# A change to a kernel

A Trainium2 kernel in raw Bass. Each change is traced through the code before it is run; then its result is given, and at the end why.

## The inputs

From the reference program:

~~~python
kernel_name = 'mk_gnn_resnorm_d4_gnn_r32_29bca6'
~~~

The reference program's inputs, by name, type and shape:

~~~text
x: float32 [3125, 128]
src: int32 [100000]
dst: int32 [100000]
edge_attr_32: float32 [100000, 32]
edge_attr_64: float32 [100000, 64]
edge_weight: float32 [100000]
L0_gnn_msg_w1: float32 [320, 128]
L0_gnn_msg_b1: float32 [128]
L0_gnn_ln1_g: float32 [128]
L0_gnn_ln1_b: float32 [128]
L0_gnn_msg_w2: float32 [128, 128]
L0_gnn_msg_b2: float32 [128]
L0_gnn_upd_w1: float32 [256, 128]
L0_gnn_upd_b1: float32 [128]
L0_gnn_ln2_g: float32 [128]
L0_gnn_ln2_b: float32 [128]
L0_gnn_upd_w2: float32 [128, 128]
L0_gnn_upd_b2: float32 [128]
L1_gnn_beta: float32 [1]
L1_gnn_eps: float32 [1]
L2_gnn_W1: float32 [160, 256]
L2_gnn_b1: float32 [256]
L2_gnn_g1: float32 [256]
L2_gnn_be1: float32 [256]
L2_gnn_W2: float32 [256, 128]
L2_gnn_b2: float32 [128]
L2_gnn_Wu: float32 [256, 128]
L2_gnn_bu: float32 [128]
L2_gnn_gu: float32 [128]
L2_gnn_beu: float32 [128]
L3_gnn_W: float32 [128, 256]
L3_gnn_b: float32 [128]
~~~

## The kernel

This version passes the check below. Parts that the changes do not touch are left out, as marked.

~~~python
import concourse.bass as bass
from concourse import mybir
from contextlib import ExitStack
P = 128
N = 3125
NBLK = 25
NPAD = NBLK * P
DUMMY = NPAD - 1
E = 100000
NCH = 784
EP = NCH * P
CB = 4
NBAT = NCH // CB
NG = NBAT // 2
GE = 2 * CB * P
# ... lines 16 to 23 stand in the diff
EPS = 1e-5
F32 = mybir.dt.float32
BF16 = mybir.dt.bfloat16
I32 = mybir.dt.int32
ALU = mybir.AluOpType
ACT = mybir.ActivationFunctionType
AX = mybir.AxisListType.X
class Queues:
    def __init__(self, nc, ctx, prefix="s_"):
        self.nc, self.ctx = nc, ctx
        self.q = {n: [] for n in ("pe", "dve", "act", "pool", "sp")}
        self.seen = {n: {} for n in self.q}
# ... lines 36 to 43 left out
    def wait(self, eng, after):
        for tok in after:
            if tok is None:
                continue
            if isinstance(tok, list):
                self.wait(eng, tok)
                continue
            name, v = tok
            if self.seen[eng].get(name, 0) < v:
                self.seen[eng][name] = v
                s = self.sems[name]
                self.q[eng].append(lambda e, s=s, v=v: e.wait_ge(s, v))
    def op(self, eng, fn, *after):
        self.wait(eng, after)
        name = self.own[eng]
        self.count[name] += 1
        s = self.sems[name]
        self.q[eng].append(lambda e: fn(e).then_inc(s, 1))
        return (name, self.count[name])
    def dma(self, eng, name, fn, *after):
        self.wait(eng, after)
        self.count[name] += 16
        s = self.sems[name]
        self.q[eng].append(lambda e: fn(e).then_inc(s, 16))
        return (name, self.count[name])
    def dma_either(self, eng, name, cond, yes, no, *after):
        self.wait(eng, after)
# ... lines 71 to 79 left out
    def branch(self, other, cond):
        for eng, q in self.q.items():
            def go(e, eng=eng, sub=list(other.q[eng])):
                with e.If(cond(eng)):
                    for f in sub:
                        f(e)
            q.append(go)
    def barrier(self):
        toks = [(n, c) for n, c in self.count.items() if c]
        for eng in self.q:
            self.wait(eng, toks)
class Arena:
    def __init__(self, t, words):
        self.t, self.words, self.at = t, words, 0
    def reset(self):
        self.at = 0
    def get(self, *shape, dt=F32):
        n = 1
        for s in shape:
            n *= s
        w = n if dt != BF16 else (n + 1) // 2
        w = (w + 7) // 8 * 8
        assert self.at + w <= self.words, (self.at, w)
        v = self.t[:, self.at:self.at + w]
        self.at += w
        if dt != F32:
            v = v.bitcast(dt)
        v = v[:, 0:n]
        if len(shape) == 2:
            v = v.rearrange("p (a b) -> p a b", b=shape[1])
        if len(shape) == 3:
            v = v.rearrange("p (a b c) -> p a b c", b=shape[1], c=shape[2])
        return v
def build(nc, A, out):
    with ExitStack() as ctx:
        Q = Queues(nc, ctx)
        op, dma = Q.op, Q.dma
        def sb(name, shape, dt=F32):
            return ctx.enter_context(nc.sbuf_tensor(name, [P] + shape, dt))
        def dram(name, shape, dt=F32):
            return nc.dram_tensor(name, shape, dt).ap()
        AW = 40400
        arena = Arena(sb("arena", [AW]), AW)
        PS = ctx.enter_context(nc.psum_tensor("PS", [P, 4096], F32))
        def bank(i, n=512):
            return PS[:, 512 * i:512 * i + n]
        ident = sb("ident", [P])
        ltri = sb("ltri", [P])
        iotaf = sb("iotaf", [P])
        pcol = sb("pcol", [1])
        nodeid = sb("nodeid", [NBLK])
        onesF = sb("onesF", [P])
        xn = sb("xn", [NBLK, P])
        srcF = sb("srcF", [NCH])
        srcI = sb("srcI", [NCH], I32)
        dstF = sb("dstF", [NCH])
        loF = sb("loF", [NCH])
        hiF = sb("hiF", [NCH])
        idxG = sb("idxG", [NCH], I32)
        wcol = sb("wcol", [NG])
        d0I = sb("d0I", [NG], I32)
        flag = sb("flag", [2], I32)
        eF = sb("eF", [NCH])
        beta = sb("beta", [1])
        epsc = sb("epsc", [1])
        endI = sb("endI", [NBLK], I32)
        deg = sb("deg", [NBLK])
        has = sb("has", [NBLK])
        Mx = sb("Mx", [NBLK])
        Sx = sb("Sx", [NBLK])
        small = sb("small", [16, NBLK])
        W1ab = sb("W1ab", [2 * P])
        We = sb("We", [2 * P])
        cols = sb("cols", [8])
        wA = sb("wA", [2 * P])
        wB = sb("wB", [2 * P])
# ... lines 156 to 161 stand in the diff
        sF = dram("sF", (EP,))
# ... lines 163 to 169 stand in the diff
        Rs = dram("Rs", (EP, 99))
        eTs = dram("eTs", (96, EP))
        srt = dram("srt", (3, EP + 1))
        S32 = dram("S32", (P, EP), BF16)
        T0 = dram("T0", (NPAD, 2 * P))
        T1 = dram("T1", (NPAD, XW))
        T2 = dram("T2", (NPAD, 2 * P))
        T3 = dram("T3", (NPAD, P))
        tabs = [dram(f"tab{k}", (TR, XW)) for k in range(KT)]
        H0 = dram("H0", (EP, P))
        H1 = dram("H1", (EP, P))
        H2 = dram("H2", (EP, 2 * P))
        H3 = dram("H3", (EP, P))
        s_ld = Q.sem("s_ld")
        s_st = Q.sem("s_st")
        s_init = Q.sem("s_init")
        s_g = Q.sem("s_g")
        def row(v, n):
            return v.rearrange("(a n) -> a n", a=1).to_broadcast([P, n])
        state = {"last": None}
        def step(eng, fn):
            state["last"] = op(eng, fn, state["last"])
            return state["last"]
        def load(fns, eng="sp", sem=s_ld):
            for fn in fns:
                tok = dma(eng, sem, fn, state["last"])
            state["last"] = [state["last"], tok]
            return tok
        op("pool", lambda e: e.memset(ident[:, :], 0.0))
        op("pool", lambda e: e.memset(ltri[:, :], 1.0))
        op("pool", lambda e: e.memset(onesF[:, :], 1.0))
        op("pool", lambda e: e.iota(iotaf[:, :], [[1, P]], base=0, channel_multiplier=0,
                                    allow_small_or_imprecise_dtypes=True))
        op("pool", lambda e: e.iota(pcol[:, :], [[0, 1]], base=NPAD, channel_multiplier=1,
                                    allow_small_or_imprecise_dtypes=True))
        a = op("pool", lambda e: e.iota(nodeid[:, :], [[P, NBLK]], base=0, channel_multiplier=1,
# ... lines 206 to 208 left out
        a = op("pool", lambda e: e.affine_select(out=ltri[:, :], in_=ltri[:, :], compare_op=ALU.is_gt, fill=0.0,
                                                 base=0, pattern=[[-1, P]], channel_multiplier=1), a)
        state["last"] = a
# ... lines 212 to 217 left out
        PN = PS[:, 0:NPAD].rearrange("p (b f) -> p b f", f=P)
        def center(w, n, parts, c):
# ... lines 220 to 222 left out
            step("dve", lambda e: e.tensor_scalar(w, w, small[0:parts, 7, c:c + 1], None, ALU.subtract))
# ... lines 224 to 230 left out
        def product(pairs):
            def go(e):
                for b in range(NBLK):
                    for i, (t, w) in enumerate(pairs):
# ... lines 235 to 237 left out
        def table(xT, w, width, T, big, bias=None):
            for b0 in range(0, NBLK, 13):
                nb_ = min(13, NBLK - b0)
                def go(e, b0=b0, nb_=nb_):
                    for b in range(nb_):
                        ins = e.matmul(PS[:, b * width:(b + 1) * width], xT[:, b0 + b, :], w, start=True, stop=True)
                    return ins
                step("pe", go)
                if bias is None:
                    step("act", lambda e, b0=b0, nb_=nb_: e.activation(
                        flat(big)[:, b0 * width:(b0 + nb_) * width], PS[:, 0:nb_ * width], ACT.Copy))
                else:
                    step("dve", lambda e, b0=b0, nb_=nb_: e.tensor_tensor(
                        big[:, b0:b0 + nb_, :], PS[:, 0:nb_ * width].rearrange("p (b f) -> p b f", f=width),
                        bc(bias, nb_), ALU.add))
            load([lambda e: e.dma_start(T.rearrange("(b p) d -> p b d", p=P), big)])
# ... lines 254 to 270 left out
        def rstd_of(v, rs, n):
            step("dve", lambda e: e.tensor_scalar(v, v, 1.0 / n, EPS, ALU.mult, ALU.add))
            state["last"] = rsqrt(v, rs, small[:, 14, :], small[:, 15, :], state["last"])
# ... lines 274 to 280 left out
        def ln_plain(y, sq):
            step("dve", lambda e: e.tensor_reduce(small[:, 8, :], y, AX, ALU.add))
            step("dve", lambda e: e.tensor_scalar(small[:, 8, :], small[:, 8, :], 1.0 / P, None, ALU.mult))
            step("dve", lambda e: e.tensor_tensor(y, y, bf(small[:, 8, :]), ALU.subtract))
# ... lines 285 to 288 left out
        def gather_ends(H, w, dst):
            load([lambda e, b=b: e.indirect_dma_start(
                out=dst[:, b, :], out_offset=None, in_=H,
                in_offset=bass.IndirectOffsetOnAxis(ap=endI[:, b:b + 1], axis=0)) for b in range(NBLK)],
                "pool", s_g)
        ring_sems = {}
        def ring(name, n):
            if name not in ring_sems:
                ring_sems[name] = [Q.sem(f"{name}{i}") for i in range(n)]
            return ring_sems[name]
        def gather(sems, b, T, idx, dst, *after):
            s = sems[b % len(sems)]
            for c in range(CB):
                tok = dma("pool", s, lambda e, c=c: e.indirect_dma_start(
                    out=dst[:, c, :], out_offset=None, in_=T,
                    in_offset=bass.IndirectOffsetOnAxis(ap=idx[:, CB * b + c:CB * b + c + 1], axis=0)), *after)
            return tok
        def pipeline(stages):
            last = max(lag for lag, _ in stages)
            for i in range(NBAT + last):
# ... lines 309 to 316 left out
        o_sem, tab_sem = ring("so", 3), ring("tb", KT)
# ... lines 318 to 323 left out
        def grow(v, g):
            return row(v[g * GE:(g + 1) * GE], GE)
# ... lines 326 to 334 left out
        def backend2(b, nh, psB, s, Ob, H):
# ... lines 336 to 344 left out
            put("so", b, dma("sp", o_sem[b % 3], lambda e: e.dma_start(
                H[b * CB * P:(b + 1) * CB * P, :].rearrange("(c p) f -> p c f", p=P), Ob[b % 3]), g0("O", b)))
        def rows_load(b, rowsR, R, n=4):
            if b % 2 == 0:
                g = b // 2
                put("kR", g, dma("sp", k_sem[g % n], lambda e: e.dma_start(rowsR[g % n], grow(R, g)),
# ... lines 351 to 354 left out
        def sort_by_destination(dI, dFt, sFt, wI, dPf):
            L = Queues(nc, ctx, "f_")
            s_l, s_k, s_r = L.sem("f_l"), L.sem("f_k"), L.sem("f_r")
            for eng in Q.q:
                Q.wait(eng, [state["last"]])
                Q.q[eng].append(lambda e, eng=eng: unsorted.update(
                    {eng: e.value_load(flag[0:1, 1:2], min_val=0, max_val=EP)}))
# ... lines 362 to 377 left out
            l = L.dma("sp", s_l, lambda e: e.dma_start(keyR.rearrange("(p j) -> p j", j=NCH), keyI), l)
            col = keyI.bitcast(F32)
            loop_sem = L.sem("f_loop")
            for w in range(8):
                k = L.dma("sp", s_k, lambda e, w=w: e.dma_start(
                    keys.bitcast(I32), row(keyR[w * KW:(w + 1) * KW], KW)), l, z)
                L.wait("dve", [k])
                def count(e, w=w):
                    s = L.sems[loop_sem]
                    with e.Fori(0, NCH) as j:
                        e.tensor_scalar(jk, keys, col[:, bass.ds(j, 1)], 0.0, ALU.is_lt, ALU.add,
                                        accum_out=rk[:, bass.ds(j, 1)]).then_inc(s, 1)
# ... lines 390 to 393 left out
                L.wait("dve", [z])
# ... lines 395 to 400 left out
            L.barrier()
# ... lines 402 to 404 left out
            with nc.allow_non_contiguous_dma(reason="edge features beside each other"):
                for q in range(NCH // J):
                    j0, r = q * J, R[q % 2]
                    a = L.dma("sp", rl[q % 2][0], lambda e, r=r, j0=j0: e.dma_start(
                        r[:, :, 0:64], A["ea64"].rearrange("(p j) f -> p j f", j=NCH)[:, j0:j0 + J, :]), done.get(q - 2))
                    b = L.dma("sp", rl[q % 2][1], lambda e, r=r, j0=j0: e.dma_start(
                        r[:, :, 64:96], A["ea32"].rearrange("(p j) f -> p j f", j=NCH)[:, j0:j0 + J, :]), done.get(q - 2))
                    def lists(e, r=r, j0=j0):
                        e.tensor_copy(r[:, :, 96], dFt[:, j0:j0 + J])
                        e.tensor_copy(r[:, :, 97], sFt[:, j0:j0 + J])
                        return e.tensor_copy(r[:, :, 98], wI[:, j0:j0 + J])
                    c = L.op("dve", lists, done.get(q - 2))
                    for j in range(J):
                        done[q] = L.dma("pool", rs[q % 2], lambda e, r=r, j=j, j0=j0: e.indirect_dma_start(
                            out=Rs, out_offset=bass.IndirectOffsetOnAxis(ap=rankI[:, j0 + j:j0 + j + 1], axis=0),
                            in_=r[:, j, :], in_offset=None), a, b, c)
            L.barrier()
            ws = [L.sem(f"f_w{i}") for i in range(2)]
            done, ld = {}, {}
            L.dma("sp", s_l, lambda e: e.dma_start(srt[0:1, 0:1], neg1[0:1, :]))
            for q in range(NCH // J):
                r, o = R[q % 2], O[q % 2]
                a = L.dma("sp", rl[q % 2][0], lambda e, r=r, q=q: e.dma_start(
                    r, Rs[q * J * P:(q + 1) * J * P, :].rearrange("(j p) f -> p j f", p=P)), ld.get(q - 2))
                def tr(e, r=r):
                    for j in range(J):
                        ins = e.transpose(PS[0:FW, j * P:(j + 1) * P], r[:, j, :], ident[:, :])
                    return ins
                ld[q] = t = L.op("pe", tr, a, done.get(q - 1))
                c = L.op("dve", lambda e, o=o: e.tensor_copy(o[0:FW, :], PS[0:FW, 0:J * P]), t, done.get(q - 2))
                L.dma("sp", ws[q % 2], lambda e, o=o, q=q: e.dma_start(
                    eTs[:, q * J * P:(q + 1) * J * P], o[0:96, :]), c)
                done[q] = L.dma("sp", ws[q % 2], lambda e, o=o, q=q: e.dma_start(
                    srt[:, 1 + q * J * P:1 + (q + 1) * J * P], o[96:99, :]), c)
            L.barrier()
            for i, (t, o) in enumerate(((dFt, 1), (sFt, 1), (wI, 1), (dPf, 0))):
                L.dma("sp", s_r, lambda e, i=i, t=t, o=o: e.dma_start(
                    t, srt[i % 3, o:o + EP].rearrange("(p j) -> p j", j=NCH)))
            L.barrier()
            Q.branch(L, lambda eng: unsorted[eng] > 0)
        def edge_features(n0, n, t, c0):
            src = A["ea64T"] if n == 64 else A["ea32T"]
            return (lambda: unsorted["sp"] > 0,
# ... lines 448 to 453 stand in the diff
            sI = arena.get(NCH, dt=I32)
            wI = arena.get(NCH)
            dFt = arena.get(NCH)
            sFt = arena.get(NCH)
            kt = arena.get(NCH)
            kb = arena.get(NCH, dt=BF16)
            nb = arena.get(NCH, dt=BF16)
            load([
                lambda e: e.dma_start(dI, A["dst"][1:EP + 1].rearrange("(p j) -> p j", j=NCH)),
                lambda e: e.dma_start(dP, A["dst"][0:EP].rearrange("(p j) -> p j", j=NCH)),
# ... lines 464 to 469 stand in the diff
            def floats(e):
                e.tensor_copy(dFt, dI)
                e.tensor_copy(sFt, sI)
                return e.tensor_copy(dPf, dP)
            step("dve", floats)
            step("dve", lambda e: e.tensor_tensor(kt, dPf, dFt, ALU.is_gt))
            step("dve", lambda e: e.tensor_reduce(small[:, 0, 0:1], kt, AX, ALU.add))
            step("pe", lambda e: e.matmul(PS[:, 0:1], onesF[:, :], small[:, 0, 0:1], start=True, stop=True))
            step("dve", lambda e: e.tensor_copy(flag[:, 1:2], PS[:, 0:1]))
# ... lines 479 to 518 stand in the diff
                        o = 1024 * i + 112 * t + (64 if t >= 4 else 0)
                        ins = e.transpose(PS[:, o:o + 112], rows[0:112, i, t, :], ident[0:112, 0:112])
                return ins
            step("pe", tr_lists)
            def ev_lists(e):
                for i, d in enumerate((srcF, dstF, eF)):
                    e.tensor_copy(d[:, 0:448], PS[:, 1024 * i:1024 * i + 448])
                    e.tensor_copy(d[:, 448:784], PS[:, 1024 * i + 512:1024 * i + 848])
                    if i == 0:
                        e.tensor_copy(srcI[:, 0:448], PS[:, 0:448])
# ... lines 529 to 576 stand in the diff
            step("dve", windows)
            step("dve", lambda e: e.tensor_scalar(out_w, rel, float(P), None, ALU.is_ge))
            fl = out_w.rearrange("p g c -> p (g c)")
            def outside(e):
                e.tensor_reduce(small[:, 13, 0:1], fl, AX, ALU.add)
                return e.scalar_tensor_tensor(out=rel.rearrange("p g c -> p (g c)"), in0=dstF[:, :],
                                              scalar=-float(DUMMY), in1=fl, op0=ALU.add, op1=ALU.mult)
# ... lines 584 to 616 stand in the diff
            NR = 7
            Gs = [arena.get(CB, 2 * P) for _ in range(NR)]
            eT = [arena.get(GE) for _ in range(3)]
            sR = [arena.get(GE) for _ in range(3)]
            wR = [arena.get(GE) for _ in range(3)]
            dR = [arena.get(GE) for _ in range(3)]
            kR = [arena.get(GE, dt=BF16) for _ in range(4)]
            Tw = [arena.get(2 * P) for _ in range(4)]
            OT = [arena.get(CB * P) for _ in range(2)]
            r1 = [arena.get(CB * P) for _ in range(2)]
            r2 = [arena.get(CB, P) for _ in range(2)]
            s1 = [arena.get(CB * P) for _ in range(2)]
# ... lines 629 to 634 left out
            X2 = [arena.get(CB, XW) for _ in range(3)]
# ... lines 636 to 645 left out
            sg = [arena.get(C2) for _ in range(4)]
            OL = arena.get(C2, P)
            OH = arena.get(C2, NBLK)
            fst = arena.get(C2)
            RH = arena.get(C2, 2, NBLK)
            DM = [arena.get(C2 + 1, NBLK) for _ in range(2)]
            DS = [arena.get(C2 + 1, NBLK) for _ in range(2)]
            DX = arena.get(C2 + 1, NBLK)
            op("dve", lambda e: e.memset(DM[0][:, C2, :], -BIG))
            op("dve", lambda e: e.memset(DS[0][:, C2, :], 0.0))
            for x2 in X2:
                op("dve", lambda e, x2=x2: e.memset(x2[:, :, P:XW], 0.0))
# ... lines 658 to 663 stand in the diff
            psC = PS[:, 0:1024]
            def L0_rows(b):
                if b % 2 == 0:
                    g = b // 2
                    put("eT", g, Q.dma_either("sp", e_sem[g % 3], *edge_features(0, 64, eT[g % 3][0:64, :], g * GE),
                                              g0("C", b - 5)))
                    put("sR", g, dma("sp", s_sem[g % 3], lambda e: e.dma_start(sR[g % 3], grow(sF, g)), g0("S1", b - 5)))
                    put("wR", g, dma("sp", w_sem[g % 3], lambda e: e.dma_start(wR[g % 3], grow(wF, g)), g0("S", b - 5)))
                    put("dR", g, dma("sp", d_sem[g % 3], lambda e: e.dma_start(dR[g % 3], grow(dF, g)), g0("OT", b - 5)))
                    put("kR", g, dma("sp", k_sem[g % 4], lambda e: e.dma_start(kR[g % 4], grow(keepR, g)),
                                     g0("scan", b - 7)))
                    def window(e):
                        v = e.value_load(d0I[0:1, g:g + 1], min_val=0, max_val=NPAD - 1)
                        return e.dma_start(Tw[g % 4], T0b[bass.ds(v, P), :])
                    put("Tw", g, dma("sp", t_sem[g % 4], window, g0("C", b - 7)))
            def L0_gather(b):
                put("gs", b, gather(gs_sem[0:NR], b, T0, srcI, Gs[b % NR], g0("T", b - NR)))
            def L0_outside(b):
                seen = dict(Q.seen["pool"])
                got = g0("gs", b)
                x = gx_sem[0]
                def go(e):
                    with e.If(out_of_window["v"] > 0):
                        e.wait_ge(Q.sems[got[0]], got[1])
                        for c in range(CB):
                            e.indirect_dma_start(
                                out=Gs[b % NR][:, c, :], out_offset=None, in_=T0b[:, :],
                                in_offset=bass.IndirectOffsetOnAxis(ap=idxG[:, CB * b + c:CB * b + c + 1], axis=0),
                                compute_op=ALU.add).then_inc(Q.sems[x], 16)
                        e.wait_ge(Q.sems[x], 16 * CB * (b + 1))
                Q.q["pool"].append(go)
                assert seen == Q.seen["pool"]
# ... lines 696 to 701 left out
            def L0_C(b):
                g, h0 = b // 2, b % 2 * CB * P
                def C(e):
                    for c in range(CB):
                        e.matmul(psC[:, c * 2 * P:(c + 1) * 2 * P], eT[g % 3][0:65, h0 + c * P:h0 + (c + 1) * P],
                                 We[0:65, :], start=True, stop=False)
# ... lines 708 to 721 left out
            def L0_V(b):
                def V(e):
                    for c in range(CB):
                        ins = e.activation(Vm[b % 2][:, c, :], Sm[b % 6][:, c, :], ACT.Copy, bias=-MASK, scale=MASK,
                                           accum_out=cn[b % 8][:, c:c + 1])
                    return ins
                put("V", b, op("act", V, g0("S1", b), g0("ex", b - 2), g0("X", b - 8)))
            def L0_S2(b):
# ... lines 730 to 743 left out
                for k in range(max(len(steps), len(mine))):
                    if k < len(steps):
                        tok = op("dve", steps[k], tok or rs_after(b - 1))
                    if k < len(mine):
                        last = op("dve", mine[k], *after)
                put("S", b, last)
# ... lines 750 to 753 left out
                def S3(e):
                    e.tensor_scalar(mm[b % 4], mg[g % 4][:, o:o + CB], -1.0, None, ALU.mult)
                    return e.scalar_tensor_tensor(out=mF[b % 2], in0=cb[g % 4][:, o:o + CB], scalar=float(EP),
                                                  in1=srcF[:, sl], op0=ALU.mult, op1=ALU.add)
                put("S3", b, op("dve", S3, g0("S", b), g0("ex", b - 4), g0("S4", b - 2)))
            def L0_S4(b):
                put("S4", b, op("dve", lambda e: e.tensor_scalar(iA[b % 10], mF[b % 2], pcol[:, 0:1], None, ALU.min),
                                g0("S3", b), g0("sc", b - 10)))
            def L0_sq(b):
                g, o, t = b // 2, b % 2 * CB, Gs[b % NR]
                def sq(e):
                    for c in range(CB):
                        for hh in range(2):
                            i = 2 * (o + c) + hh
                            ins = e.activation(ja[:, 2 * c + hh, :], t[:, c, hh * P:(hh + 1) * P], ACT.Square,
                                               accum_out=var[g % 3][:, i:i + 1])
                    return ins
                put("sq", b, op("act", sq, g0("t", b), g0("rs", 2 * g - 5), g0("sq", b - 1)))
            def L0_ex(b):
                g, o = b // 2, b % 2 * CB
                def ex(e):
                    for c in range(CB):
                        ins = e.activation(Vm[b % 2][:, c, :], Vm[b % 2][:, c, :], ACT.Exp,
                                           bias=mm[b % 4][:, c:c + 1], accum_out=sg[g % 4][:, o + c:o + c + 1])
# ... lines 778 to 794 left out
            def L0_A(b):
# ... lines 796 to 799 left out
                def onehot(e):
                    e.tensor_tensor(OL, bc(iotaf[:, :], C2), bf(loF[:, sl]), ALU.is_equal)
                    e.tensor_tensor(OH, bc(iotaf[:, 0:NBLK], C2), bf(hiF[:, sl], NBLK), ALU.is_equal)
# ... lines 803 to 819 left out
            def L0_dm(b):
# ... lines 821 to 830 left out
                put("df", b, op("dve", lambda e: e.tensor_tensor(DX, dm, bc(dmn[:, C2, :], C2 + 1), ALU.subtract),
# ... lines 832 to 859 left out
            def L0_r(b):
                def r(e):
                    e.activation(r1[b % 2], bank(2), ACT.Relu, bias=cols[:, 1:2], scale=cols[:, 0:1])
                    return e.activation(flat(r2[b % 2]), bank(3), ACT.Relu, bias=cols[:, 1:2], scale=cols[:, 0:1])
# ... lines 864 to 878 left out
            def L0_OR(b):
# ... lines 880 to 883 left out
                put("so", b, dma("sp", o_sem[b % 2], lambda e: e.dma_start(
# ... lines 885 to 892 left out
            def L0_X(b):
                def X(e):
                    e.activation(X2[b % 3][:, :, P], cn[b % 8], ACT.Copy, bias=float(P), scale=1.0 / MASK)
                    return e.activation(X2[b % 3][:, :, 0:P], bank(6).rearrange("p (c f) -> p c f", f=P), ACT.Copy)
                put("X", b, op("act", X, g0("SS", b), g0("sc", b - 3)))
            def L0_scatter(b):
                toks = []
                for c in range(CB):
                    k = CB * b + c
                    prev = tk.get(("tab", k - KT))
                    tok = dma("pool", tab_sem[k % KT], lambda e, c=c, k=k: e.indirect_dma_start(
                        out=tabs[k % KT], out_offset=bass.IndirectOffsetOnAxis(ap=iA[b % 10][:, c:c + 1], axis=0),
                        in_=X2[b % 3][:, c, :], in_offset=None, compute_op=ALU.add), g0("X", b), g0("S4", b), prev)
# ... lines 906 to 912 left out
            last = g0("red", NBAT - 1)
            op("dve", lambda e: e.tensor_copy(Mx[:, :], DM[NG % 2][:, C2, :]), last)
            op("dve", lambda e: e.tensor_copy(Sx[:, :], DS[NG % 2][:, C2, :]), last)
        def L0_nodes():
            Q.barrier()
# ... lines 918 to 924 left out
            xT = arena.get(NBLK, P)
# ... lines 926 to 963 left out
        def L1_table():
            Q.barrier()
# ... lines 966 to 982 left out
        def L1_edges():
            Q.barrier()
# ... lines 985 to 997 left out
            def cut_load(b):
                if b % 2 == 0:
                    g = b // 2
                    sl = slice(256 * g, 256 * g + 256)
                    put("eq", g, Q.dma_either("sp", e_sem[g % 2], lambda: unsorted["sp"] > 0,
# ... lines 1003 to 1010 left out
            def cut_r(b):
                if b % 2 == 0:
                    g = b // 2
                    put("r1", g, op("dve", lambda e: e.tensor_tensor(er[g % 2], eq[g % 2], e3[g % 2][:, 0, :],
                                                                     ALU.subtract), g0("c1", g), g0("c3", g - 2)))
# ... lines 1016 to 1020 left out
            def cut_3(b):
                if b % 2 == 0:
                    g = b // 2
                    put("c3", g, op("dve", lambda e: e.tensor_tensor(e3[g % 2][:, 2, :], er[g % 2], e3[g % 2][:, 1, :],
                                                                     ALU.subtract), g0("c2", g)))
            def cut_store(b):
                if b % 2 == 0:
                    g = b // 2
                    sl = slice(256 * g, 256 * g + 256)
                    dma("sp", q_sem[g % 2], lambda e: e.dma_start(cut[:, 0:3, sl], e3[g % 2]), g0("c3", g))
                    put("sS", g, dma("sp", q_sem[g % 2], lambda e: e.dma_start(cut[:, 3, sl], e3[g % 2][:, 0, :]),
                                     g0("c3", g)))
            def L1_load(b):
                put("gs", b, gather(gsem[0:6], b, T1, srcI, G[b % 6], g0("T", b - 6)))
            def L1_front(b):
                put("pm", b, op("dve", lambda e: e.tensor_tensor(pm[b % 4], eF[:, CB * b:CB * b + CB],
                                                                 G[b % 6][:, :, P], ALU.subtract),
# ... lines 1038 to 1046 left out
            pipeline([(0, lambda b: rows_load(b, kR, keepR, 6)), (0, cut_load),
# ... lines 1048 to 1051 left out
        def L1_nodes_L2_table():
            Q.barrier()
            arena.reset()
            state["last"] = None
# ... lines 1056 to 1059 left out
            xT = arena.get(NBLK, P)
            big = arena.get(NBLK, 2 * P)
            gather_ends(H1, P, F)
            step("dve", lambda e: e.tensor_tensor(F, F, bf(has[:, :]), ALU.mult))
# ... lines 1064 to 1067 left out
            W1 = A["L2_gnn_W1"]
            load([lambda e: e.dma_start(W1ab[:, :], W1[0:P, :]),
                  lambda e: e.dma_start(wD[:, :], row(A["L2_gnn_b1"], 2 * P))] +
                 [lambda e, k=k: e.dma_start(wC[32 * k:32 * k + 32, :], W1[P:P + 32, :]) for k in range(4)] +
                 [lambda e, i=i, n=n: e.dma_start(cols[:, 2 * i:2 * i + 2], A[n].rearrange("(h n) -> n h", n=P),
                                                  allow_slow_non_contiguous=True)
                  for i, n in enumerate(("L2_gnn_g1", "L2_gnn_be1"))])
            center(W1ab[:, :], 2 * P, P, 0)
# ... lines 1076 to 1079 left out
            step("dve", lambda e: e.tensor_tensor(wC[:, :], wC[:, :], cut[0], ALU.subtract))
            step("dve", lambda e: e.tensor_copy(cut[1], wC[:, :]))
            step("dve", lambda e: e.tensor_tensor(cut[2], wC[:, :], cut[1], ALU.subtract))
# ... lines 1083 to 1089 left out
            transposed(xn, xT)
            table(xT, W1ab[:, :], 2 * P, T2, big, wD[:, :])
        def L2_edges():
            Q.barrier()
            arena.reset()
# ... lines 1095 to 1106 left out
            def L2_rows(b):
                rows_load(b, kR, keepR, 6)
                if b % 2 == 0:
                    g = b // 2
                    put("eT", g, dma("sp", e_sem[g % 3], lambda e: e.dma_start(eT[g % 3], S32[:, g * GE:(g + 1) * GE]),
                                     g0("C", b - 5)))
            def L2_load(b):
                put("gs", b, gather(gsem, b, T2, srcI, G[b % 10], g0("T", b - 10)))
            psC = PS[:, 0:1024]
# ... lines 1116 to 1127 left out
            def L2_sq(b):
                q, o, t = b // 4, b % 4 * CB, G[b % 10]
                def sq(e):
                    for c in range(CB):
                        ins = e.activation(ja[:, c, :], t[:, c, :], ACT.Square, accum_out=var[q % 3][:, o + c:o + c + 1])
# ... lines 1133 to 1155 left out
            def L2_r(b):
                def r(e):
                    for h in range(2):
                        ins = e.activation(hT[b % 2][:, h, :], bank(2 + h), ACT.Gelu, bias=cols[:, 2 + h:3 + h],
                                           scale=cols[:, h:h + 1])
# ... lines 1161 to 1165 left out
            def L2_back(b):
                backend2(b, 2, PS[:, 2048:3072], s2, Ob, H2)
            pipeline([(0, L2_rows), (3, L2_t), (9, L2_T), (2, L2_front), (9, L2_r), (11, L2_back), (3, L2_sq), (10, L2_scan),
                      (4, L2_rstd), (8, L2_D), (0, L2_load)])
        def L2_nodes_L3_table():
            Q.barrier()
            arena.reset()
            state["last"] = None
# ... lines 1174 to 1177 left out
            xT = arena.get(NBLK, P)
            aT = arena.get(NBLK, P)
            bT = arena.get(NBLK, P)
            load([lambda e: e.dma_start(wA[:, 0:P], A["L2_gnn_W2"][0:P, :]),
                  lambda e: e.dma_start(wA[:, P:2 * P], A["L2_gnn_W2"][P:2 * P, :]),
                  lambda e: e.dma_start(wB[:, 0:P], A["L2_gnn_Wu"][0:P, :]),
                  lambda e: e.dma_start(wB[:, P:2 * P], A["L2_gnn_Wu"][P:2 * P, :]),
                  lambda e: e.dma_start(wC[:, 0:P], A["WaT"][:, :]),
                  lambda e: e.dma_start(wD[:, 0:P], A["WbT"][:, :])] +
                 [lambda e, i=i, n=n: e.dma_start(v_[:, i, 0:P], row(A[n], P)) for i, n in enumerate(
# ... lines 1188 to 1191 left out
            step("dve", lambda e: e.tensor_tensor(wC[:, 0:P], wC[:, 0:P], wD[:, 0:P], ALU.subtract))
            gather_ends(H2, 2 * P, F)
            step("dve", lambda e: e.tensor_tensor(F, F, bf(has[:, :], 2 * P), ALU.mult))
# ... lines 1195 to 1197 left out
            step("dve", lambda e: e.tensor_tensor(Y, bc(v_[:, 0, 0:P]), bf(deg[:, :]), ALU.mult))
            step("dve", lambda e: e.tensor_tensor(Y, Y, PN, ALU.add))
            transposed(Y, aT)
            transposed(xn, xT)
            product([(xT, wB[:, 0:P]), (aT, wB[:, P:2 * P])])
# ... lines 1203 to 1208 left out
            transposed(xn, xT)
            product([(xT, wD[:, 0:P])])
            step("act", lambda e: e.activation(Y, PN, ACT.Copy))
            load([lambda e: e.dma_start(T3.rearrange("(b p) d -> p b d", p=P), Y)])
        def L3_edges():
            Q.barrier()
            arena.reset()
# ... lines 1216 to 1220 left out
            def L3_load(b):
                put("gs", b, gather(gsem[0:6], b, T3, srcI, G[b % 6], g0("T", b - 6)))
# ... lines 1223 to 1228 left out
            pipeline([(0, lambda b: rows_load(b, kR, negR, 6)),
# ... lines 1230 to 1232 left out
        def L3_nodes():
            Q.barrier()
            arena.reset()
            state["last"] = None
# ... lines 1237 to 1239 left out
            Z = arena.get(NBLK, P)
            xT = arena.get(NBLK, P)
            gather_ends(H3, P, F)
            transposed(xn, xT)
            product([(xT, wC[:, 0:P])])
            step("dve", lambda e: e.tensor_tensor(Y, PN, bc(v_[:, 4, 0:P]), ALU.add))
            step("dve", lambda e: e.tensor_tensor(Y, Y, F, ALU.add))
            step("dve", lambda e: e.tensor_tensor(Y, Y, bf(has[:, :]), ALU.mult))
            step("dve", lambda e: e.tensor_tensor(Y, Y, xn[:, :, :], ALU.add))
            ln_plain(Y, Z)
            nf = N // P
            load([lambda e: e.dma_start(out[0:nf * P, :].rearrange("(b p) d -> p b d", p=P), xn[:, 0:nf, :]),
# ... lines 1252 to 1258 stand in the diff
        L1_edges()
        L1_nodes_L2_table()
        L2_edges()
        L2_nodes_L3_table()
        L3_edges()
        L3_nodes()
        block = ctx.enter_context(nc.Block())
        @block.sync
        def _(e):
            for f in Q.q["sp"]:
                f(e)
        @block.tensor
        def _(e):
            for f in Q.q["pe"]:
                f(e)
        @block.vector
        def _(e):
            for f in Q.q["dve"]:
                f(e)
        @block.scalar
        def _(e):
            for f in Q.q["act"]:
                f(e)
        @block.gpsimd
        def _(e):
            for f in Q.q["pool"]:
                f(e)
def kernel(**inputs):
# ... lines 1287 to 1292 left out
    x = padded(a.pop("x"), NPAD, 0)
# ... lines 1294 to 1304 left out
    feed, A = {}, {}
    for name, v in arrays.items():
        feed[f"in_{name}"] = np.ascontiguousarray(v)
        A[name] = nc.dram_tensor(f"in_{name}", v.shape, mybir.dt.from_np(v.dtype), kind="ExternalInput").ap()
    out = nc.dram_tensor("out_x", (N, P), F32, kind="ExternalOutput").ap()
    build(nc, A, out)
    r = run_bass_kernel_spmd(nc, [feed], core_ids=[0])
    return r.results[0]["out_x"]
~~~

## The check

Each version is built for the chip and then run in the instruction-level simulator with its race detector on. The run must end, and the outputs must be finite and agree with the reference within bounds. A version can fail by a data race, a semaphore race, a deadlock, NaN or inf, wrong values, a read of memory that it has not written, or a refusal by the build. The simulator fills memory that was never written with NaN and refuses most reads of bytes that still belong to an earlier tile.

## Change 1, to the kernel above

~~~diff
--- before.py
+++ after.py
@@ -16,8 +16,6 @@
 TR = NPAD + P
 KT = 4
 XW = 132
-SUB = 28
-NSAMP = NCH * P // SUB
 BIG = 3.0e38
 MASK = 2.0 ** 120
 MAGIC = float(0x5f3759df)
@@ -156,6 +154,7 @@
         wC = sb("wC", [2 * P])
         wD = sb("wD", [2 * P])
         vec = sb("vec", [5, P])
+        onep = sb("onep", [1])
         wX = sb("wX", [2 * P], BF16)
         wY = sb("wY", [2 * P], BF16)
         dF = dram("dF", (EP,))
@@ -163,7 +162,6 @@
         wF = dram("wF", (EP,))
         keepR = dram("keepR", (EP,), BF16)
         negR = dram("negR", (EP,), BF16)
-        sampR = dram("sampR", (NSAMP,))
         ubR = dram("ubR", (NPAD + 1,))
         T0b = dram("T0b", (TR, 2 * P))
         keyR = dram("keyR", (EP,), I32)
@@ -448,6 +446,7 @@
                     lambda e: e.dma_start(t, eTs[n0:n0 + n, c0:c0 + GE]),
                     lambda e: e.dma_start(t, src[:, c0:c0 + GE]))
         def edge_lists():
+            w1 = A["L0_gnn_msg_w1"]
             dI = arena.get(NCH, dt=I32)
             dP = arena.get(NCH, dt=I32)
             dPf = arena.get(NCH)
@@ -464,6 +463,12 @@
                 lambda e: e.dma_start(sI, A["src"].rearrange("(p j) -> p j", j=NCH)),
                 lambda e: e.dma_start(wI, A["edge_weight"].rearrange("(p j) -> p j", j=NCH)),
                 lambda e: e.dma_start(xn[:, :, :], A["x"].rearrange("(b p) d -> p b d", p=P)),
+                lambda e: e.dma_start(W1ab[:, 0:P], w1[0:P, :]),
+                lambda e: e.dma_start(W1ab[:, P:2 * P], w1[P:2 * P, :]),
+                lambda e: e.dma_start(We[0:64, 0:P], w1[2 * P:2 * P + 64, :]),
+                lambda e: e.dma_start(We[64:65, 0:P], A["L0_gnn_msg_b1"].rearrange("(a n) -> a n", a=1)),
+                lambda e: e.dma_start(cols[:, 0:1], A["L0_gnn_ln1_g"].rearrange("(n a) -> n a", a=1)),
+                lambda e: e.dma_start(cols[:, 1:2], A["L0_gnn_ln1_b"].rearrange("(n a) -> n a", a=1)),
                 lambda e: e.dma_start(beta[:, :], row(A["L1_gnn_beta"], 1)),
                 lambda e: e.dma_start(epsc[:, :], row(A["L1_gnn_eps"], 1)),
             ])
@@ -479,40 +484,34 @@
             mark = arena.at
             sort_by_destination(dI, dFt, sFt, wI, dPf)
             arena.at = mark
-            samp = arena.get(SUB)
             rows = arena.get(3, 7, P)
-            sampB = arena.get(NSAMP)
-            junk = arena.get(NSAMP)
-            zero = arena.get(3 * TR)
-            sub = arena.get(NBLK, SUB)
-            onep = arena.get(1)
+            sampB = arena.get(NCH)
+            junk = arena.get(NCH)
+            zero = arena.get(TR // P * XW)
+            sub = arena.get(NBLK, P)
+            op("pool", lambda e: e.memset(zero, 0.0), state["last"])
+            zeroed = op("pool", lambda e: e.memset(onep[:, :], 0.0))
             def conv(e):
                 e.tensor_tensor(kt, dFt, dPf, ALU.is_equal)
-                e.memset(zero, 0.0)
-                e.memset(onep, 0.0)
-                e.memset(samp, 0.0)
                 return e.tensor_scalar(wI, wI, beta[:, 0:1], None, ALU.mult)
             step("dve", conv)
             def conv2(e):
                 e.tensor_copy(kb, kt)
-                e.tensor_copy(samp, dFt.rearrange("p (a b) -> p a b", b=SUB)[:, :, 0])
                 return e.tensor_scalar(nb, kt, -1.0, BIG, ALU.add, ALU.mult)
             step("dve", conv2)
-            for k in range(KT):
-                dma("sp", s_init, lambda e, k=k: e.dma_start(
-                    tabs[k].rearrange("(p r) c -> p (r c)", p=P), zero[:, 0:TR // P * XW]), state["last"])
             load([
                 lambda e: e.dma_start(dF.rearrange("(p j) -> p j", j=NCH), dFt),
                 lambda e: e.dma_start(sF.rearrange("(p j) -> p j", j=NCH), sFt),
                 lambda e: e.dma_start(wF.rearrange("(p j) -> p j", j=NCH), wI),
-                lambda e: e.dma_start(keepR.rearrange("(p j) -> p j", j=NCH), kb),
-                lambda e: e.dma_start(negR.rearrange("(p j) -> p j", j=NCH), nb),
-                lambda e: e.dma_start(sampR.rearrange("(p j) -> p j", j=SUB), samp),
             ])
-            dma("sp", s_init, lambda e: e.dma_start(T0b[NPAD:TR, :], zero[:, 0:2 * P]), state["last"])
             load([lambda e, i=i, t=t: e.dma_start(rows[0:112, i, :, :], t.rearrange("(t q p) -> q t p", q=112, p=P))
-                  for i, t in enumerate((sF, dF, wF))] +
-                 [lambda e: e.dma_start(sampB, row(sampR, NSAMP))])
+                  for i, t in enumerate((sF, dF, wF))])
+            dma("sp", s_init, lambda e: e.dma_start(keepR.rearrange("(p j) -> p j", j=NCH), kb))
+            dma("sp", s_init, lambda e: e.dma_start(negR.rearrange("(p j) -> p j", j=NCH), nb))
+            dma("sp", s_init, lambda e: e.dma_start(T0b[NPAD:TR, :], zero[:, 0:2 * P]), zeroed)
+            for k in range(KT):
+                dma("sp", s_init, lambda e, k=k: e.dma_start(
+                    tabs[k].rearrange("(p r) c -> p (r c)", p=P), zero), zeroed)
             def tr_lists(e):
                 for i in range(3):
                     for t in range(7):
@@ -529,48 +528,43 @@
                         ins = e.tensor_copy(srcI[:, 448:784], PS[:, 512:848])
                 return ins
             step("dve", ev_lists)
-            for b in range(NBLK):
-                step("dve", lambda e, b=b: e.tensor_scalar(junk, sampB, nodeid[:, b:b + 1], 0.0, ALU.is_le, ALU.add,
-                                                           accum_out=small[:, 0, b:b + 1]))
+            def first_dst(e):
+                e.matmul(PS[:, 3072:3584], onesF[0:1, :], dstF[0:1, 0:512], start=True, stop=True)
+                return e.matmul(PS[:, 3584:3856], onesF[0:1, :], dstF[0:1, 512:784], start=True, stop=True)
+            step("pe", first_dst)
+            step("dve", lambda e: e.tensor_copy(sampB, PS[:, 3072:3856]))
+            lists = state["last"]
+            L0_tables()
+            state["last"] = lists
+            def whole(e):
+                for b in range(NBLK):
+                    ins = e.tensor_scalar(junk, sampB, nodeid[:, b:b + 1], 0.0, ALU.is_le, ALU.add,
+                                          accum_out=small[:, 0, b:b + 1])
+                return ins
+            step("dve", whole)
             kI = small[:, 1, :].bitcast(I32)
             step("dve", lambda e: e.tensor_scalar(small[:, 2, :], small[:, 0, :], -1.0, 0.0, ALU.add, ALU.max))
             step("dve", lambda e: e.tensor_copy(kI, small[:, 2, :]))
-            dF28 = dF.rearrange("(s i) -> s i", i=SUB)
-            load([lambda e, b=b: e.indirect_dma_start(
-                out=sub[:, b, :], out_offset=None, in_=dF28,
-                in_offset=bass.IndirectOffsetOnAxis(ap=kI[:, b:b + 1], axis=0)) for b in range(NBLK)],
-                "pool", s_g)
-            def cnt28(e):
-                for b in range(NBLK):
-                    ins = e.tensor_scalar(junk[:, SUB * b:SUB * b + SUB], sub[:, b, :], nodeid[:, b:b + 1], 0.0, ALU.is_le, ALU.add,
-                                          accum_out=small[:, 3, b:b + 1])
-                return ins
-            step("dve", cnt28)
-            step("dve", lambda e: e.scalar_tensor_tensor(out=small[:, 4, :], in0=small[:, 2, :], scalar=float(SUB),
-                                                         in1=small[:, 3, :], op0=ALU.mult, op1=ALU.add))
-            step("dve", lambda e: e.tensor_scalar(endI[:, :], small[:, 4, :], -1.0, 0.0, ALU.add, ALU.max))
-            with nc.allow_non_contiguous_dma(reason="3200 counts, once"):
-                load([lambda e: e.dma_start(ubR[0:1].rearrange("(a b) -> a b", a=1), onep[0:1, 0:1]),
-                      lambda e: e.dma_start(ubR[1:NPAD + 1].rearrange("(b p) -> p b", p=P), small[:, 4, :],
-                                            allow_slow_non_contiguous=True)])
-                load([lambda e: e.dma_start(small[:, 5, :], ubR[0:NPAD].rearrange("(b p) -> p b", p=P),
-                                            allow_slow_non_contiguous=True)])
-            step("dve", lambda e: e.tensor_tensor(deg[:, :], small[:, 4, :], small[:, 5, :], ALU.subtract))
-            step("dve", lambda e: e.tensor_scalar(has[:, :], deg[:, :], 0.5, None, ALU.is_gt))
+            dFc = dF.rearrange("(s i) -> s i", i=P)
+            state["last"], lists = dma("pool", s_g, lambda e: e.indirect_dma_start(
+                out=sub[:, 0, :], out_offset=None, in_=dFc,
+                in_offset=bass.IndirectOffsetOnAxis(ap=kI[:, 0:1], axis=0)), state["last"]), state["last"]
+            for b in range(1, NBLK):
+                state["last"] = dma("pool", s_g, lambda e, b=b: e.indirect_dma_start(
+                    out=sub[:, b, :], out_offset=None, in_=dFc,
+                    in_offset=bass.IndirectOffsetOnAxis(ap=kI[:, b:b + 1], axis=0)))
+            gathered, state["last"] = state["last"], lists
             loI, hiI = arena.get(NCH, dt=I32), arena.get(NCH, dt=I32)
             d0B, rel, out_w = arena.get(NG), arena.get(NG, 8), arena.get(NG, 8)
             def digits(e):
                 e.tensor_scalar(loI, srcI[:, :], 127, None, ALU.bitwise_and)
+                e.tensor_copy(d0B, sampB.rearrange("p (g c) -> p g c", c=8)[:, :, 0])
+                e.tensor_scalar(small[:, 12, 0:1], pcol[:, :], -float(NPAD), None, ALU.add)
                 return e.tensor_scalar(hiI, srcI[:, :], 7, None, ALU.logical_shift_right)
             step("dve", digits)
-            def digits2(e):
+            def windows(e):
                 e.tensor_copy(loF[:, :], loI)
-                return e.tensor_copy(hiF[:, :], hiI)
-            step("dve", digits2)
-            step("pe", lambda e: e.matmul(PS[:, 0:NG], onesF[0:1, :], dstF[0:1, 0:NCH:8], start=True, stop=True))
-            step("dve", lambda e: e.tensor_copy(d0B, PS[:, 0:NG]))
-            step("dve", lambda e: e.tensor_scalar(small[:, 12, 0:1], pcol[:, :], -float(NPAD), None, ALU.add))
-            def windows(e):
+                e.tensor_copy(hiF[:, :], hiI)
                 e.tensor_scalar(wcol[:, :], d0B, small[:, 12, 0:1], None, ALU.add)
                 e.tensor_copy(d0I[:, :], d0B)
                 return e.tensor_tensor(rel, dstF[:, :].rearrange("p (g c) -> p g c", c=8), bf(d0B, 8), ALU.subtract)
@@ -584,33 +578,39 @@
             step("dve", outside)
             step("dve", lambda e: e.tensor_scalar(idxG[:, :], rel.rearrange("p g c -> p (g c)"), float(DUMMY), None,
                                                   ALU.add))
-            step("pe", lambda e: e.matmul(PS[:, 0:1], onesF[:, :], small[:, 13, 0:1], start=True, stop=True))
-            step("dve", lambda e: e.tensor_copy(flag[:, 0:1], PS[:, 0:1]))
+            step("pe", lambda e: e.matmul(PS[:, 4000:4001], onesF[:, :], small[:, 13, 0:1], start=True, stop=True))
+            step("dve", lambda e: e.tensor_copy(flag[:, 0:1], PS[:, 4000:4001]))
+            Q.wait("dve", [gathered])
+            def within(e):
+                for b in range(NBLK):
+                    ins = e.tensor_scalar(junk[:, 0:P], sub[:, b, :], nodeid[:, b:b + 1], 0.0, ALU.is_le, ALU.add,
+                                          accum_out=small[:, 3, b:b + 1])
+                return ins
+            step("dve", within)
+            step("dve", lambda e: e.scalar_tensor_tensor(out=small[:, 4, :], in0=small[:, 2, :], scalar=float(P),
+                                                         in1=small[:, 3, :], op0=ALU.mult, op1=ALU.add))
+            step("dve", lambda e: e.tensor_scalar(endI[:, :], small[:, 4, :], -1.0, 0.0, ALU.add, ALU.max))
+        def degrees():
+            with nc.allow_non_contiguous_dma(reason="3200 counts, once"):
+                load([lambda e: e.dma_start(ubR[0:1].rearrange("(a b) -> a b", a=1), onep[0:1, 0:1]),
+                      lambda e: e.dma_start(ubR[1:NPAD + 1].rearrange("(b p) -> p b", p=P), small[:, 4, :],
+                                            allow_slow_non_contiguous=True)])
+                load([lambda e: e.dma_start(small[:, 5, :], ubR[0:NPAD].rearrange("(b p) -> p b", p=P),
+                                            allow_slow_non_contiguous=True)])
+            step("dve", lambda e: e.tensor_tensor(deg[:, :], small[:, 4, :], small[:, 5, :], ALU.subtract))
+            step("dve", lambda e: e.tensor_scalar(has[:, :], deg[:, :], 0.5, None, ALU.is_gt))
         def L0_tables():
-            Q.barrier()
-            arena.reset()
-            state["last"] = None
             xT = arena.get(NBLK, P)
             big = arena.get(NBLK, 2 * P)
-            w1 = A["L0_gnn_msg_w1"]
-            load([lambda e: e.dma_start(W1ab[:, 0:P], w1[0:P, :]),
-                  lambda e: e.dma_start(W1ab[:, P:2 * P], w1[P:2 * P, :]),
-                  lambda e: e.dma_start(We[0:64, 0:P], w1[2 * P:2 * P + 64, :]),
-                  lambda e: e.dma_start(We[64:65, 0:P], A["L0_gnn_msg_b1"].rearrange("(a n) -> a n", a=1)),
-                  lambda e: e.dma_start(cols[:, 0:1], A["L0_gnn_ln1_g"].rearrange("(n a) -> n a", a=1)),
-                  lambda e: e.dma_start(cols[:, 1:2], A["L0_gnn_ln1_b"].rearrange("(n a) -> n a", a=1))])
             center(W1ab[:, 0:P], P, P, 0)
             center(W1ab[:, P:2 * P], P, P, 1)
             center(We[0:65, 0:P], P, 65, 2)
             step("dve", lambda e: e.tensor_copy(We[0:65, P:2 * P], We[0:65, 0:P]))
             transposed(xn, xT)
             table(xT, W1ab[:, :], 2 * P, T0, big)
-            W1ba = arena.get(2 * P)
-            def swap(e):
-                e.tensor_copy(W1ba[:, 0:P], W1ab[:, P:2 * P])
-                return e.tensor_copy(W1ba[:, P:2 * P], W1ab[:, 0:P])
-            step("dve", swap)
-            table(xT, W1ba, 2 * P, T0b[0:NPAD, :], big)
+            swapped = T0b[0:NPAD, :].rearrange("(b p) d -> p b d", p=P)
+            load([lambda e: e.dma_start(swapped[:, :, 0:P], big[:, :, P:2 * P]),
+                  lambda e: e.dma_start(swapped[:, :, P:2 * P], big[:, :, 0:P])])
         def L0_edges():
             Q.barrier()
             arena.reset()
@@ -658,6 +658,8 @@
             for t in eT:
                 op("dve", lambda e, t=t: e.memset(t[64:65, :], 1.0))
             Q.barrier()
+            state["last"] = None
+            degrees()
             out_of_window = {}
             Q.q["pool"].append(lambda e: out_of_window.update(v=e.value_load(flag[0:1, 0:1], min_val=0,
                                                                              max_val=EP)))
@@ -1252,7 +1254,6 @@
                   lambda e: e.dma_start(out[nf * P:N, :], xn[0:N - nf * P, nf, :])])
             Q.barrier()
         edge_lists()
-        L0_tables()
         L0_edges()
         L0_nodes()
         L1_table()
~~~

### Trace

1. The diff in order.
- Constants: `SUB` and `NSAMP` go.
- SBUF and DRAM: `onep` [128,1] becomes its own tensor; `sampR` goes.
- First load: adds `W1ab`, `We`, `cols` on `s_ld`.
- Arena: `samp` goes; `sampB` and `junk` are 784 words, `zero` 26*132 = 3432, `sub` [25,128].
- Pool: memsets of `zero` and `onep`, token `zeroed`.
- `s_init` DMAs: `keepR`, `negR`, the `T0b` tail and four `tabs` move behind the `rows` loads.
- PE/DVE: `first_dst` writes PS 3072:3856 (banks 6, 7), copied to `sampB`.
- `L0_tables()` is called inside `edge_lists`, without barrier or arena reset; `state["last"]` returns to `lists`.
- DVE: `whole` holds 25 counts in one op. Pool: 25 gathers of 128-wide rows on `s_g`, token `gathered`.
- `digits`, `windows` regrouped; the flag matmul moves to PS column 4000.
- DVE: `within` holds 25 counts in one op.
- `degrees()` runs in `L0_edges` after the second barrier.
- `T0b` is filled from halves of `big`.

2. Arena. The eight 784-word lists give 6272 words, `kb` and `nb` 784 more: 7056. `rows` 2688, `sampB` and `junk` 1568, `zero` 3432, `sub` 3200: 17944. `xT` 3200 and `big` 6400: 27544. `loI`, `hiI` 1568, `d0B` 104, `rel` and `out_w` 1568: 30784, below 40400. Without a reset, `xT` and `big` overlay no live list. This closes.

3. Zero fill. `e.memset(zero, 0.0)` waits for `state["last"]`; the region may have been used by the sort, whose branch ends in `L.barrier()` on every engine. `zeroed` is the Pool count after both memsets, so it is reached only when both have incremented. The table view is 128 by 26*132 = 3432, matching `zero`. The stores of `kb` and `nb` carry no `after`, but SP waited for `conv2` in the load before them. This closes.

4. Sampling values. With `(t q p)`, `dstF[p, j]` is the destination of edge 128j+p. Partition 0 therefore holds the first destination of each chunk. `first_dst` broadcasts 512 columns into bank 6 and 272 into bank 7; each matmul stays in its bank. For a node with count c, `small[:,2]` = max(c-1, 0), and the row of `dFc` is chunk c-1. The last possible row is 783. The end is 128*(c-1) plus the count inside; for c = 0 both terms are zero. `d0B` takes columns 0, 8, ..., 776, the same values as the removed matmul. The values are right.

5. PSUM order. Could `table` overwrite `sampB`'s source? `L0_tables` starts with `state["last"]` at the `sampB` copy, so bank 6 is read first. A table pass uses at most 13*256 = 3328 columns, banks 0 to 6. The flag matmul is in bank 7 (column 4000), clear of ACT's reads of banks 0 to 6. `center` and `transposed` are partly left out, so their own PSUM and `small` use cannot be confirmed beyond the printed `small[..., 7, ...]` and `PN`.

6. T0b. `W1ba` swapped the two 128-column halves, and `swapped[:, :, 0:P] <- big[:, :, P:2 * P]` does the same to the product. `load` waits for the ACT copy and for the `T0` store. Rows 3200 to 3327 come from `zero`. The first barrier of `L0_edges` waits for all of it before the arena is reused. This closes.

7. Gathers. The first waits for `kI`; the next 24 have no argument but follow on Pool after that wait. `dF` was stored and awaited ahead of the `rows` load, which the chain passes through. `Q.wait("dve", [gathered])` asks for the full count of `s_g`, covering all 25. This closes.

8. `degrees`. `onep` and `small[:, 4, :]` are complete before the barrier; `ubR` is read back after both writes are awaited. `deg` and `has` are read later, behind the barrier of `L0_nodes`. No printed edge line touches `small` rows 4 and 5.

9. `whole`. Trip b=0 writes all of `junk` (784 words per partition) and `small[:, 0, 0:1]`. Trip b=1 writes all of `junk` again and `small[:, 0, 1:2]`, and so on to b=24. `op` puts `.then_inc(s, 1)` only on the returned instruction, so trips 0 to 23 carry no increment and there is no wait between any two. The accumulator columns are disjoint; the main outputs are the same bytes. The removed code used one `step` per block, each awaiting the one before.

10. Does anything else order those 25 writes? The Trainium skill's VectorE page describes a DRAIN between ops, but warns that it is a start-to-start gap and not a visibility fence: a successor can see the tail of an earlier write stale. That shows a predecessor's writes still outstanding when the next op runs. It does not state that write-after-write goes wrong on silicon, and the junk values are never read, so numbers would survive. The check, however, concerns unordered accesses and not only values.

11. How does the printed code treat scratch outputs? `cnt28` gave each block its own slice, `junk[:, SUB * b:SUB * b + SUB]`, and `sq` gives every trip its own row of `ja`. `L0_sq` also awaits `g0("sq", b - 1)` on the same ACT queue; its printed writes are `ja`, shared by all batches, and `var` columns, so that wait serves the reuse of `ja`. The sort's `count` rewrites `jk` with an increment on each trip; the lines after it are left out. These fit a rule that same-engine rewrites on DVE and ACT need a wait or an explicit drain.

12. `within` repeats the pattern: 25 writes to `junk[:, 0:P]`, one increment at the end, where `cnt28` had disjoint slices. Its first write is ordered against `whole` by the intervening steps; its trips among themselves are not.

13. Weighing. Space, values, DMA counts, PSUM banks and the moved table work all close on the printed lines. What stands open is the repeated write of `junk` in `whole`, present on every build and met before `within`. If the detector treats same-engine write-after-write as unordered, as the waits and separate slices in the code suggest, the run is expected to stop in `whole` with a data race. The remaining doubt is whether it accepts in-order VectorE writes; in that case nothing else found would stop the run.

Verdict before the run: it fails with a data race (chance of passing: 30 in 100).

### Result

The version failed with a data race.

~~~text
RaceCondition: Single-core race (core 0)
READ(dstF) without proper synchronization with prior op WRITE(dstF) which is DVE instruction #15, but this READ is only synchronized with DVE instructions through #14.
Prior Instruction I-26413 : DVE TensorCopy out=[dt.float32@dstF_set:[[784, 128], [1, 448]]] in=[dt.float32@PS_set+1024:[[4096, 128], [1, 448]]] 
Current Instruction I-7569 :  PE Matmult wait:S[s_dve]>=7 out=[dt.float32@PS_set+3072:[[4096, 128], [1, 512]]] in=[dt.float32@dstF_set:[[784, 1], [1, 512]], dt.float32@onesF_set:[[128, 1], [1, 128]]] start_tensor_calc=True stop_tensor_calc=True tile_size=(32, 128) tile_position=(0, 0) 
~~~

## Trying a fix

The PE matmul in `first_dst` reads `dstF` after `s_dve>=7`, which covers DVE instructions through #14; the `dstF` write is #15. Token 7 belongs to `ev_lists`. Two `srcF` copies are #11 and #12, two `srcI` copies #13 and #14. Only the last is assigned to `ins`, so `op` puts the increment there, before the `dstF` and `eF` copies. The change exposed this by adding `first_dst` directly behind it; earlier, later DVE steps intervened. The repair must return the last `eF` copy, which covers every reader. Another incomplete ordering lies in `whole` and `within`: steps 9 and 12 found their trips rewriting `junk` without a wait, a likely next race. Separate steps order the former; writing `sub` in place gives the latter disjoint outputs.

~~~diff
--- before.py
+++ after.py
@@ -523,8 +523,8 @@
                 for i, d in enumerate((srcF, dstF, eF)):
                     e.tensor_copy(d[:, 0:448], PS[:, 1024 * i:1024 * i + 448])
-                    e.tensor_copy(d[:, 448:784], PS[:, 1024 * i + 512:1024 * i + 848])
+                    ins = e.tensor_copy(d[:, 448:784], PS[:, 1024 * i + 512:1024 * i + 848])
                     if i == 0:
                         e.tensor_copy(srcI[:, 0:448], PS[:, 0:448])
-                        ins = e.tensor_copy(srcI[:, 448:784], PS[:, 512:848])
+                        e.tensor_copy(srcI[:, 448:784], PS[:, 512:848])
                 return ins
             step("dve", ev_lists)
@@ -537,10 +537,7 @@
             L0_tables()
             state["last"] = lists
-            def whole(e):
-                for b in range(NBLK):
-                    ins = e.tensor_scalar(junk, sampB, nodeid[:, b:b + 1], 0.0, ALU.is_le, ALU.add,
-                                          accum_out=small[:, 0, b:b + 1])
-                return ins
-            step("dve", whole)
+            for b in range(NBLK):
+                step("dve", lambda e, b=b: e.tensor_scalar(junk, sampB, nodeid[:, b:b + 1], 0.0, ALU.is_le, ALU.add,
+                                                           accum_out=small[:, 0, b:b + 1]))
             kI = small[:, 1, :].bitcast(I32)
             step("dve", lambda e: e.tensor_scalar(small[:, 2, :], small[:, 0, :], -1.0, 0.0, ALU.add, ALU.max))
@@ -584,5 +581,5 @@
             def within(e):
                 for b in range(NBLK):
-                    ins = e.tensor_scalar(junk[:, 0:P], sub[:, b, :], nodeid[:, b:b + 1], 0.0, ALU.is_le, ALU.add,
+                    ins = e.tensor_scalar(sub[:, b, :], sub[:, b, :], nodeid[:, b:b + 1], 0.0, ALU.is_le, ALU.add,
                                           accum_out=small[:, 3, b:b + 1])
                 return ins
~~~

Token 7 now rests on the second `eF` copy, behind both `dstF` copies, so the matmul waits for all its inputs. The count stays one per `op`. The 25 counts each await the previous one, and `within` overwrites only slices of `sub` that nothing reads afterwards. No arena space is added. The remaining risk is in the left-out parts of `center` and `transposed`, now run without a barrier, and in the moved `degrees`; the printed lines show no conflict. Chance of passing: 77 in 100.

The patched version passed the check.

The run confirms the patch on the simulator (it was not run on a chip): moving `ins` cures the reported fault. "The repair must return the last `eF` copy" is too strong: the second `dstF` copy would have covered `first_dst` too. The `whole` and `within` hunks were not tested alone, so whether the `junk` rewrites fail the check stays open. Separate steps give up the merge in `whole`.

## Why change 1 failed

The deciding rule is in the code: `fn(e).then_inc(s, 1)` marks only the returned instruction. The Trainium skill's PSUM page adds that engine-attached updates fire on that instruction's completion. The kernel before the change had the same `return ins`; 25 awaited counting steps shielded its matmul on `dstF[0:1, 0:NCH:8]`. A chip could be harmed: PE may read `dstF` before or during its copy and broadcast stale values into `sampB`.

The trace in hindsight. The forecast was right by a wrong cause. Steps 9 to 13 blamed `junk`; step 13's "expected to stop in `whole`" is false, since the check stopped at `first_dst`, queued earlier. Its claim that "values" close on the printed lines is false too: step 4's "The values are right" holds only once `dstF` is written, and the step did not check which copy carried the increment. Step 9 stated the needed rule, increment only on the returned instruction, and the trace applied it to `whole` and, in step 12, to `within`, but not to `ev_lists`.

The runs leave the repeated `junk` writes open: no run reached them unordered. In the patched version each count that writes `junk` is its own step, awaiting the one before, and `within` writes to `sub[:, b, :]` instead. The rule that step 11 reads from the code is not settled by the runs, and some lines beside those it cites are left out.

To carry over. When an access is ordered only by the token of a multi-instruction op, check which instruction carries the increment and whether every access that must come first is at or before that instruction; later ops may have been covering a token taken too early.
